# A change to a kernel

A Trainium2 kernel in raw Bass. Each change is traced through the code before it is run; then its result is given, and at the end why.

## The kernel

This version passes the check below. Parts that the changes do not touch are left out, as marked.

~~~python
import itertools
from contextlib import ExitStack
import concourse.bass as bass
from concourse import mybir
F32 = mybir.dt.float32
BF16 = mybir.dt.bfloat16
I32 = mybir.dt.int32
U8 = mybir.dt.uint8
ALU = mybir.AluOpType
ACT = mybir.ActivationFunctionType
AX = mybir.AxisListType
ds = bass.ds
P = 128
# ... lines 14 to 16 left out
NE = 16
# ... lines 18 to 25 left out
ROUTED = -(-((4 * NB * P + NE * (P - 1)) // P) // 8) * 8
# ... lines 27 to 31 left out
class Chain:
    def __init__(self, eng, sem, base=0):
        self.eng, self.sem, self.base, self.n = eng, sem, base, 0
    def __call__(self, ins):
        ins.then_inc(self.sem, 1)
        self.n += 1
        self.eng.wait_ge(self.sem, self.base + self.n)
# ... lines 39 to 57 left out
def each_of_four(eng, body):
    with eng.Fori(0, NB // 4) as j:
        for u in range(4):
            def part(view, u=u):
# ... lines 62 to 83 left out
def _build(nc, io, top):
    def sb(name, shape, dt=F32, at=None):
        return (at or top).enter_context(nc.sbuf_tensor(name, shape, dt))
    WEIGHTS = 20 * C * 2 * 176 + 16 * 2 * D + 6 * D
    bank = [top.enter_context(nc.psum_tensor(f"bank{i}", [P, 512], F32)) for i in range(8)]
# ... lines 89 to 94 left out
    ident = sb("ident", [P, P])
    ones = sb("ones", [P, P])
# ... lines 97 to 110 left out
    small, at = {"mask": sb("mask", [P, NB, P], U8), "l2_b2": sb("l2_b2", [18, D])}, 0
# ... lines 112 to 124 left out
    numbers = sb("numbers", [P, ROUTED])
    own_slot = sb("own_slot", [P, ROUTED])
# ... lines 127 to 134 left out
    MIDDLE = 7
    ctxT_loaded, pack_loaded, late_loaded, rest_loaded = (
        top.enter_context(nc.semaphore(n)) for n in ("ctxT_loaded", "pack_loaded", "late_loaded", "rest_loaded"))
# ... lines 138 to 159 left out
        gu, dn, _, _, shared_dn = moe_views(layer)
# ... lines 161 to 163 left out
    def carver(layer=None):
        names = [k for k, _ in PACKED]
        begin, end = (sum(n for _, n in PACKED[:names.index(k)]) for k in ("l0_gamma", "l1_router"))
        space, at, limit = (pack, [begin], end) if layer == 1 else (weights, [18 * (C * 2 * 128 + D)], WEIGHTS)
# ... lines 168 to 202 left out
    def setup_and_decay(measure, root, stats_ready, rooted, zeroed):
        with ExitStack() as st:
            sem = lambda n: nc.alloc_semaphore(f"l0a_{n}")
            x_in = [sem(f"x_in{i}") for i in range(4)]
            ctx_in = [sem(f"ctx_in{i}") for i in range(4)]
            (cleared, gates_ready, own, cw_ready, based, beta_added, sums_done, sumT_ready, in_done, inT_ready,
             s_done, s_copied, spread, summed, g_ready, x_ready, w_ready) = (
                sem(n) for n in ("cleared", "gates", "own", "cw", "based", "beta", "sums", "sumT", "in", "inT",
# ... lines 211 to 238 left out
            def _(act):
# ... lines 240 to 252 left out
                nc.scalar.copy(summary, bank[1][0:NB, D:2 * D]).then_inc(s_copied, 1)
            @block.gpsimd
            def _(pool):
                nc.gpsimd.memset(ident[:], 0.0).then_inc(cleared, 1)
                nc.gpsimd.memset(ones[:], 1.0).then_inc(cleared, 1)
                nc.gpsimd.memset(neg_half[:], -0.5).then_inc(cleared, 1)
                pool.iota(numbers_i[:], pattern=[[1, ROUTED]], base=0, channel_multiplier=0).then_inc(cleared, 1)
# ... lines 260 to 292 left out
            def _(dve):
# ... lines 294 to 309 left out
                dve.sem_inc(cw_ready, 1)
# ... lines 311 to 331 left out
                nc.vector.tensor_copy(sumT[:], bank[0][:, 0:32].rearrange("p (b c) -> p c b", c=C)).then_inc(sumT_ready, 1)
# ... lines 333 to 349 left out
                for b in range(NB):
                    dve.wait_ge(spread, b + 1)
                    nc.vector.tensor_tensor(xn[:, b, :], xn[:, b, :], bank[2 + b % 6][:, 0:D], ALU.add).then_inc(summed, 1)
# ... lines 353 to 394 left out
    def linear(measure, root, stats_ready, rooted, kept, blocked):
        with ExitStack() as st:
            sem = lambda n: nc.alloc_semaphore(f"l0f_{n}")
            normed, turned, xT_ready, y_ready, biased, added, own = (
                sem(n) for n in ("normed", "turned", "xT", "y", "biased", "added", "own"))
# ... lines 400 to 405 left out
            def _(pool):
                for b in range(NB):
                    pool.wait_ge(normed, b + 1)
# ... lines 409 to 415 left out
            def _(pe):
                def turn(b):
                    pe.wait_ge(normed, b + 1)
# ... lines 419 to 435 left out
            def _(act):
                def norm(b):
                    nc.scalar.activation(xn[:, b, :], x[:, b, :], ACT.Identity, bias=offset[:, b:b + 1],
                                         scale=rstd[:, b:b + 1]).then_inc(normed, 1)
# ... lines 440 to 466 left out
    def masked_attention(measure, root, stats_ready, rooted, kept, blocked):
        carve = carver(1)
        with ExitStack() as st:
            sem = lambda n: nc.alloc_semaphore(f"l1a_{n}")
            (normed, turned, xT_ready, s_ready, m_ready, shift_ready, exp_ready, e_turned, eT_ready, y_ready, own,
             factor_ready, added) = (sem(n) for n in ("normed", "turned", "xT", "s", "m", "shift", "exp", "et", "eT",
# ... lines 473 to 481 left out
            b_in, b_parted, b_own, b_out, b_back = (sem(n) for n in ("b_in", "b_part", "b_own", "b_out", "b_back"))
# ... lines 483 to 508 left out
            def _(pe):
                pe.wait_ge(ctxT_loaded, 16)
                def turn(b):
                    pe.wait_ge(normed, b + 1)
# ... lines 513 to 517 left out
                def scores(b):
# ... lines 519 to 525 left out
                def turn_e(b):
# ... lines 527 to 529 left out
                    nc.tensor.transpose(ET[b % 2][:, 0:P], e[:, b % 2, :], ident[:]).then_inc(e_turned, 1)
# ... lines 531 to 546 left out
            def _(act):
                def norm(b):
                    nc.scalar.activation(xn[:, b, :], x[:, b, :], ACT.Identity, bias=offset[:, b:b + 1],
                                         scale=rstd[:, b:b + 1]).then_inc(normed, 1)
# ... lines 551 to 619 left out
    def many_heads(tiles, scattered):
        H, HD, G, W, N = 32, 8, 4, 32, 8
        carve = carver()
        with ExitStack() as st:
            sem = lambda n: nc.alloc_semaphore(f"l2a_{n}")
            (normed, turned, xT_ready, p_ready, squared, sum_ready, root_ready, scaled, qk_turned, q_spread, k_ready,
             vp_ready, v_ready, s_ready, e_ready, pv_done, pvT_ready, turned_back, i_ready, o_ready, added, own,
             pool_own, tri_ready, sel_ready, cnt_copied, placed, route_own, mask_ready, row_added, var_ready, rstd_ready, mean_ready, l_ready, r_normed, cleared) = (
                sem(n) for n in ("normed", "turned", "xT", "p", "sq", "sum", "root", "scaled", "qkt", "q", "k", "vp",
# ... lines 629 to 631 left out
            ready = [sem(f"ready{u}") for u in range(2)]
# ... lines 633 to 652 left out
            spare = pack_span("l0_beta", "l0_bout")
            spare2 = pack_span("l0_scale", "l0_bias")
            per_token = lambda a: a.rearrange("p (t e) -> p t e", t=NB)
            rt = dict(rep=per_token(spare[:, 0:NB * PAD]), row=spare[:, NB * PAD:(PAD + 2) * NB].rearrange(
                "p (i t) -> p i t", i=2), prob=per_token(spare2[:, 0:NB * PAD]), before=spare2[:, NB * PAD:NB * PAD + P],
                sel=carve([P, NB, NE]), acc=carve([P, NE * MIDDLE]), go_on=carve([P, NE * MIDDLE]), tiles=tiles,
# ... lines 659 to 677 left out
            def _(pool):
# ... lines 679 to 698 left out
                def scatter(t, i):
                    if (t, i) == (0, 0):
                        pool.wait_ge(placed, 2)
# ... lines 702 to 734 left out
            def _(pe):
                def small_results_taken(b):
                    if there(b - 3):
                        pe.wait_ge(l_ready, b - 2)
# ... lines 739 to 747 left out
                def scores(b, c):
# ... lines 749 to 771 left out
                def turn_qk(b):
# ... lines 773 to 777 left out
                    for i in range(2):
                        for c in range(C):
                            at = i * D + c * P
# ... lines 781 to 787 left out
                def turn_x(b):
# ... lines 789 to 794 left out
                    if there(b + 3):
                        pe.wait_ge(normed, b + 4)
# ... lines 797 to 805 left out
                def project_v(b):
# ... lines 807 to 809 left out
                    if b == count_in:
                        chosen = rt["sel"][:, 0:MIDDLE]
                        pe.wait_ge(tri_ready, 2)
                        pe.wait_ge(sel_ready, 1)
                        nc.tensor.matmul(T[:, D + NE:D + NE + n_counts], rt["before"], flat(chosen), start=True,
                                         stop=True)
# ... lines 816 to 848 left out
            def _(act):
# ... lines 850 to 869 left out
                def copy_v(b):
# ... lines 871 to 878 left out
                    if there(b - 3):
                        nc.scalar.activation(second_logits[:, b - 3, :], T[:, D:D + NE], ACT.Exp, scale=-1.0
                                             ).then_inc(l_ready, 1)
# ... lines 882 to 902 left out
            def _(dve):
# ... lines 904 to 916 left out
                def moments(side, b, at):
                    nc.vector.bn_stats(stats[:, b, :], x[:, b, :]).then_inc(mean_ready, 1)
                    dve.wait_ge(mean_ready, next(means))
                    nc.vector.bn_aggr(mv[:, side, b, :], stats[:, b, :]).then_inc(mean_ready, 1)
                    dve.wait_ge(mean_ready, next(means))
                    return nc.vector.tensor_scalar(vv[:, at % 2, side:side + 1], mv[:, side, b, 1:2], LN_EPS, None,
                                                   ALU.add)
                def norm(b):
                    if b >= 2:
                        dve.wait_ge(turned, b - 1)
                    nc.vector.tensor_scalar(xs[:, b % 2, :], x[:, b, :], mv[:, 0, b, 0:1], rr[:, b % 2, 0:1],
                                            ALU.subtract, ALU.mult).then_inc(normed, 1)
# ... lines 929 to 958 left out
                def finish(b):
# ... lines 960 to 963 left out
                    nc.vector.tensor_tensor(o[:].rearrange("p (c k) d -> p k c d", c=C),
                                            each[:, :, 0:HD].rearrange("p (k c) d -> p k c d", c=C),
                                            inv[:].rearrange("p (k c) -> p k c", c=C).unsqueeze(3)
                                            .broadcast_to([P, 4 * G, C, HD]), ALU.mult).then_inc(o_ready, 1)
# ... lines 968 to 971 left out
                def choosing():
                    dve.wait_ge(l_ready, MIDDLE)
                    yield from sigmoid_scores(route_step, rt, 0, MIDDLE)
                    yield from choose(2, dve, route_step, rt, 0, MIDDLE, sel_ready)
                def placing():
                    dve.wait_ge(l_ready, count_in - 2)
# ... lines 978 to 982 left out
                choice, placement = choosing(), placing()
# ... lines 984 to 1029 left out
    def channel_heads(rt, scattered):
        H, HD, L = 8, 16, D
        G, N, AHEAD, SB, TB = 4, 8, 14, 3, 3
        carve = carver()
        with ExitStack() as st:
            sem = lambda n: nc.alloc_semaphore(f"l3a_{n}")
            (factors, normed, k_ready, v_ready, s_ready, m_ready, m_turned, xm_ready, st_ready, e_ready, pv_done,
             pv_copied, o_turned, i_ready, o_ready, back, added, mask_ready, cleared, own, measured, var_ready,
             rooted, r_normed, r_turned, rx_ready, l_ready, l_taken, tri_ready, marked, sel_ready, counted, cnt_copied,
             route_own, placed, pool_own, *fin) = (
                sem(n) for n in ("f", "normed", "k", "v", "s", "m", "mt", "xm", "st", "e", "pv", "pvc", "ot", "i", "o",
# ... lines 1041 to 1078 left out
            def _(pool):
# ... lines 1080 to 1098 left out
                for part in (FIRST_TWO, REST):
                    nc.gpsimd.tensor_tensor(rstd[:, part], var[:, 1, part], neg_half[:, part], ALU.pow).then_inc(fin[2], 1)
                make_before(pool, rt, tri_ready)
                nc.gpsimd.tensor_copy(xn_wide[:, :, D + 4:D + 8], token_rows[:]).then_inc(marked, 1)
                nc.gpsimd.memset(rt["order"][:], 1.0).then_inc(marked, 1)
                pool.wait_ge(marked, 2)
                for i in range(2):
                    sign = 1 - 2 * i
                    nc.gpsimd.affine_select(out=rt["order"][:, i], in_=rt["order"][:, i], compare_op=ALU.is_gt, fill=0.0,
                                            base=0, pattern=[[sign, 4], [-sign, 4]], channel_multiplier=0
                                            ).then_inc(marked, 1)
                pool.wait_ge(marked, 4)
# ... lines 1111 to 1126 left out
                def scatter(t, i):
                    if i == 0 and t in (0, FIRST):
                        pool.wait_ge(placed, 2 if t == 0 else 4)
# ... lines 1130 to 1147 left out
            def _(pe):
# ... lines 1149 to 1158 left out
                def logits(r):
# ... lines 1160 to 1163 left out
                    last.then_inc(l_ready, 1)
                def count(g):
                    chosen = rt["sel"][:, slice(*groups[g])]
                    n = NE * (groups[g][1] - groups[g][0])
                    pe.wait_ge(tri_ready, 2)
                    pe.wait_ge(sel_ready, g + 1)
                    nc.tensor.matmul(T[:, L + NE:L + NE + n], rt["before"][:], flat(chosen), start=True, stop=True)
                    nc.tensor.matmul(T[:, L + NE + n:L + NE + 2 * n].rearrange("p (e t) -> p e t", e=NE), ones[:],
                                     chosen.rearrange("p t e -> p e t"), start=True, stop=True).then_inc(counted, 1)
# ... lines 1173 to 1210 left out
                def pair(t):
                    queries = [divmod(s, N) for s in (t + AHEAD, t + AHEAD + 1) if s < N * NB]
                    keys = [divmod(k, N) for k in (t, t + 1) if 0 <= k < N * NB]
                    for bs, ns in queries:
                        if ns == 0:
                            pe.wait_ge(normed, 2 * (bs + 1))
# ... lines 1217 to 1269 left out
            def _(act):
                def norm(b):
                    for j in range(2):
                        nc.scalar.activation(xh[b % 2][:, j, :], x[:, b, :], ACT.Identity, bias=nm[:, j, b:b + 1],
                                             scale=rs[:, j, b:b + 1]).then_inc(normed, 1)
# ... lines 1275 to 1277 left out
                for t, b, n in steps():
# ... lines 1279 to 1289 left out
                    if n == 1 and there(b - 3):
                        act.wait_ge(l_ready, b - 2)
                        if b in count_in:
                            act.wait_ge(counted, count_in.index(b) + 1)
# ... lines 1294 to 1304 left out
                    if n == 7 and there(b - 2):
                        act.wait_ge(r_turned, b - 1)
                        if b >= 4:
                            act.wait_ge(l_ready, b - 3)
                        nc.scalar.copy(flat(xT[:, b % 2]), T[:, L:2 * L]).then_inc(rx_ready, 1)
            @block.vector
            def _(dve):
# ... lines 1312 to 1319 left out
                for i, part in enumerate((FIRST_TWO, REST)):
# ... lines 1321 to 1324 left out
                    nc.vector.tensor_tensor(nm[:, 1, part], rs[:, 1, part], nmean[:, part], ALU.mult).then_inc(factors, 1)
                dve.wait_ge(cleared, 4)
                def peaks(s):
# ... lines 1328 to 1332 left out
                    at = HD + 32 * g
# ... lines 1334 to 1344 left out
                def divide(b):
# ... lines 1346 to 1351 left out
                    for j in range(2):
                        own_rows = slice(HD * j, HD * j + HD)
                        nc.vector.tensor_tensor(
                            o[:].rearrange("p (k w) -> p k w", w=32)[:, :, own_rows],
                            T[:, j * L:(j + 1) * L].rearrange("p (k w) -> p k w", w=32)[:, :, own_rows],
                            inv[:, j].unsqueeze(2).broadcast_to([P, 2 * G, HD]), ALU.mult).then_inc(o_ready, 1)
# ... lines 1358 to 1366 left out
                def placing(g):
                    n = NE * (groups[g][1] - groups[g][0])
                    counts = rt["pairs"][:, 0:2 * n]
                    dve.wait_ge(counted, g + 1)
# ... lines 1371 to 1416 left out
        rt = {name: carve(shape) for name, shape in (
            ("scores", [P, 2 * NB * PAD]), ("row", [P, 2, NB]), ("sel", [P, NB, NE]), ("acc", [P, NE * NB]),
            ("go_on", [P, NE * NB]), ("tiles", [P, 3, NE]), ("before", [P, P]))}
# ... lines 1420 to 1474 left out
    def choose(layer, dve, step, rt, t0, t1, sel_ready):
        k, n, sl = MOE[layer]["k"], t1 - t0, slice(t0, t1)
        prob, rep = rt["prob"], rt["rep"]
        for i in range(t0, t1):
            nc.vector.max(best[:, i, :], prob[:, i, 0:NE]).then_inc(step.sem, 1)
# ... lines 1480 to 1482 left out
        dve.wait_ge(step.sem, step.base + step.n)
        step(nc.vector.memset(best[:, sl, k:8], FILL))
        for i in range(t0, t1):
            nc.vector.match_replace(rep[:, i, :], best[:, i, :], prob[:, i, :], TAKEN).then_inc(step.sem, 1)
# ... lines 1487 to 1489 left out
        dve.wait_ge(step.sem, step.base + step.n)
        step(nc.vector.tensor_scalar(rt["sel"][:, sl], rep[:, sl, 0:NE], TAKEN, None, ALU.is_equal))
        dve.sem_inc(sel_ready, 1)
        yield
    def share_out(layer, step, rt, t0, t1):
        n, sl = t1 - t0, slice(t0, t1)
        total, w = rt["row"][:, 0, sl], comb[:, sl, 0:NE]
        score = rt["lg"][:, sl, 0:NE] if layer == 3 else rt["prob"][:, sl, 0:NE]
        step(nc.vector.tensor_tensor(w, rt["sel"][:, sl], score, ALU.mult))
        step(nc.vector.tensor_reduce(total, w, AX.X, ALU.add))
# ... lines 1500 to 1507 left out
        step(nc.vector.tensor_tensor(w, w, total.unsqueeze(2).broadcast_to([P, n, NE]), ALU.mult))
        yield
    def place_tokens(layer, dve, step, rt, t0, t1, counted, PRE, CNT, placed):
        k = MOE[layer]["k"]
        n, sl = t1 - t0, slice(t0, t1)
        acc, go_on = (rt[a][:, 0:NE * n].rearrange("p (e t) -> p e t", e=NE) for a in ("acc", "go_on"))
        base = rt["tiles"][:, 2, :]
# ... lines 1515 to 1518 left out
        dve.wait_ge(*counted)
        step(nc.vector.tensor_tensor_scan(flat(acc), flat(go_on), flat(CNT), 0.0, ALU.mult, ALU.add))
        step(nc.vector.tensor_tensor(slot[:, sl], PRE, base.unsqueeze(1).broadcast_to([P, n, NE]), ALU.add))
# ... lines 1522 to 1525 left out
        step(nc.vector.tensor_tensor(slot[:, sl], slot[:, sl], rt["sel"][:, sl], ALU.mult))
        yield
        for t in range(t0, t1):
            nc.vector.max(best[:, t, :], slot[:, t, :]).then_inc(step.sem, 1)
            if (t - t0) % 4 == 3:
                yield
        step.n += n
        dve.wait_ge(step.sem, step.base + step.n)
# ... lines 1534 to 1545 stand in the diff
                                     numbers[:, 0:NB].unsqueeze(1).broadcast_to([P, NE, NB]), ALU.is_gt))
        yield
# ... lines 1548 to 1572 stand in the diff
        yield
    def weigh_rows(layer, dve, step, rt):
        hit = rt["acc"].rearrange("p (t e) -> p t e", e=NE)
        for i in range(MOE[layer]["k"]):
            step(nc.vector.tensor_tensor(hit, slot[:], best[:, :, i:i + 1].broadcast_to([P, NB, NE]), ALU.is_equal))
            step(nc.vector.tensor_tensor(hit, hit, comb[:, :, 0:NE], ALU.mult))
            step(nc.vector.tensor_reduce(weight[:, :, i], hit, AX.X, ALU.add))
            yield
    def shape_of(layer):
        m = MOE[layer]
        routed = (m["k"] * NB * P + NE * (P - 1)) // P
        routed += -routed % 8
        return m["k"], routed
    def make_before(pool, rt, tri_ready):
        nc.gpsimd.memset(rt["before"][:], 1.0).then_inc(tri_ready, 1)
        pool.wait_ge(tri_ready, 1)
        nc.gpsimd.affine_select(out=rt["before"][:], in_=rt["before"][:], compare_op=ALU.is_gt, fill=0.0, base=0,
                                pattern=[[1, P]], channel_multiplier=-1).then_inc(tri_ready, 1)
    def mixture(layer, rt, carve, t0, scattered, late=0):
        m = MOE[layer]
        I, parts = m["I"], m["parts"]
        k, total = shape_of(layer)
# ... lines 1595 to 1597 left out
        turns = total // U - 1
        fronted = layer > 1
        R = 17 if layer == 1 else 16
        router = small[f"l{layer}_router"]
        with ExitStack() as st:
            sem = lambda n: nc.alloc_semaphore(f"m{layer}_{n}")
            (turned, xT_ready, gu_ready, sg_ready, h_ready, h_turned, hT_ready, y_ready, y_copied, ones_ready) = (
                sem(n) for n in ("turned", "xT", "gu", "sg", "h", "ht", "hT", "y", "yc", "one"))
# ... lines 1606 to 1615 stand in the diff
            h = routed_space([P, 2, I])
            hT = routed_space([kp, 2, parts, P])
            xg2 = routed_space([P, U - 2, W])
            y = routed_space([P, U, D])
            found = routed_space([P, 2, 4])
            place = routed_space([P, 4])
            ones3 = sb(f"ones3{layer}", [3, P], BF16, st)
            block = st.enter_context(nc.Block(no_gpsimd_drain=True))
            GU, HT, Y, XT = bank[0:2], bank[2:4], bank[4:6], bank[6:8]
            xg = [xs_wide[:, 0:1], xs_wide[:, 1:2]] + [xg2[:, i:i + 1] for i in range(U - 2)]
            if layer == 2:
                gb = gbias[:].rearrange("p (e n) -> p e n", e=NE)
            E_I = m["E_I"]
            whole, rest = divmod(E_I, P)
            pieces = whole + (rest > 0)
            chunks = [(p, i) for p in range(NB // 2) for i in range(pieces)]
            sh_x = [xT[:].rearrange("p i c q -> p (i c q)"), row_space[:, 0:2 * D]]
            sh_x = [a.rearrange("p (c q) -> p c q", c=C) for a in sh_x]
# ... lines 1634 to 1640 stand in the diff
            groups, starts, count_at, pace = {1: (((0, 8), (8, NB)), (0, 10), (5, 14), 2),
                                              2: (((t0, NB),), (0,), (3,), 3), 3: (((t0, NB),), (0,), (1,), 4)}[layer]
            of_group = lambda g, at: bank[3][:, at:at + NE * (groups[g][1] - groups[g][0])]
            PRE = [of_group(g, 0).rearrange("p (t e) -> p t e", e=NE) for g in range(len(groups))]
            CNT = [of_group(g, D).rearrange("p (e t) -> p e t", e=NE) for g in range(len(groups))]
            ahead = NB // 2
            late_xT = row_space[:, 7 * D:8 * D].rearrange("p (c q) -> p c q", c=C)
            front_x = lambda b: xT[:, b % 2] if b < ahead else late_xT
            front_T = lambda b: bank[4 + b % 2] if b < ahead else bank[6]
            front_L = lambda b: bank[b % 2][:, 0:R] if b < ahead else bank[6][:, D:D + R]
# ... lines 1651 to 1678 left out
            def _(pool):
                if layer < 3:
                    make_before(pool, rt, tri_ready)
                if layer == 1:
                    nc.gpsimd.tensor_copy(xn_wide[:, :, D + 4:D + 8], token_rows[:]).then_inc(marked, 1)
                    pool.wait_ge(marked, 1)
                if layer == 1:
                    pool.wait_ge(zeroed, 16 * ZEROS)
                for t in range(t0 - late // k, NB):
                    if t in [g[0] for g in groups]:
                        pool.wait_ge(placed, 2 * [g[0] for g in groups].index(t) + 2)
# ... lines 1690 to 1700 left out
            def _(sp):
# ... lines 1702 to 1705 left out
                def load(n):
                    sp.reg_load(held, n.of(tile_block))
                    at = sp.snap(held, min_val=0, max_val=NE * NB - 1)
# ... lines 1709 to 1711 left out
                    sp.dma_start(xg[n.c % U], blocks[:, ds(at, 1)]).then_inc(loaded[n.c % U], 16)
                sp.wait_ge(tiles_listed, 1)
# ... lines 1714 to 1720 left out
            def _(pe):
                def route_turn(b):
                    pe.wait_ge(normed, b + 1)
                    if b > ahead:
                        pe.wait_ge(taken, b)
                    elif 2 <= b < ahead:
                        pe.wait_ge(f_xT, b - 1)
# ... lines 1728 to 1730 left out
                    last.then_inc(f_turned, 1)
                def logits(b):
                    pe.wait_ge(f_xT, b + 1)
                    if 2 <= b < ahead:
                        pe.wait_ge(taken, b - 1)
# ... lines 1736 to 1738 left out
                    last.then_inc(l_ready, 1)
                if not fronted:
# ... lines 1741 to 1745 left out
                    pe.wait_ge(taken, ahead)
# ... lines 1747 to 1756 left out
                def turn_looped_pair(j):
                    pe.wait_ge(sh_xT, j + (looped[0] + 1))
                    pe.wait_ge(staged, j + 1)
# ... lines 1760 to 1764 left out
                def shared_gate_up(n, j=None):
# ... lines 1766 to 1771 left out
                    for side in range(2):
                        at = side * E_I + i * P
                        if i < whole:
                            for c in range(C):
                                last = nc.tensor.matmul(out[:, side * D:(side + 1) * D], shared_gu[:, c, at:at + P],
                                                        xp[:, c, :], start=(c == 0), stop=(c == C - 1))
                        else:
                            for c in range(C):
                                for u in range(2):
                                    last = nc.tensor.matmul(
                                        out[u * rest:(u + 1) * rest, side * P:(side + 1) * P],
                                        shared_gu[:, c, at:at + rest], xp[:, c, u * P:(u + 1) * P], start=(c == 0),
                                        stop=(c == C - 1), tile_position=(0, u * rest))
                    last.then_inc(sh_gu, 1)
                def shared_down(n, j=None):
                    p, i = chunks[n]
                    pe.wait_ge(sh_h, n + 1 if j is None else j * pieces + (n + 1))
                    for u in range(2):
# ... lines 1790 to 1795 left out
                        else:
                            rows = slice(u * rest, (u + 1) * rest)
# ... lines 1798 to 1801 left out
                def count(g):
                    if layer < 3:
                        pe.wait_ge(tri_ready, 2)
                    pe.wait_ge(sel_ready, g + 1)
                    if g:
                        pe.wait_ge(placed, 2 * g)
                    chosen = rt["sel"][:, slice(*groups[g])]
                    nc.tensor.matmul(PRE[g].rearrange("p t e -> p (t e)"), rt["before"][:], flat(chosen), start=True,
                                     stop=True)
                    nc.tensor.matmul(CNT[g], ones[:], chosen.rearrange("p t e -> p e t"), start=True,
                                     stop=True).then_inc(counted, 1)
                turn_pair(0)
                for n in range(len(chunks) + 2):
# ... lines 1815 to 1821 left out
                                    shared_down(m - 2, j)
                        continue
                    if n < len(chunks):
                        shared_gate_up(n)
                        p, i = chunks[n]
                        if i == min(1, pieces - 1) and p + 1 < NB // 2:
                            turn_pair(p + 1)
                    if not fronted and n < NB - ahead:
# ... lines 1830 to 1835 stand in the diff
                        logits(ahead + n)
                pe.wait_ge(sh_added, NB)
                pe.wait_ge(tiles_listed, 1)
                held = [pe.alloc_register(f"expert{layer}_{i}") for i in range(4)]
                def fetch_expert(n):
                    pe.reg_load(held[n.c % 4], n.of(tile_expert))
                def expert(n):
                    return pe.snap(held[n.c % 4], min_val=0, max_val=NE - 1)
                def turn_x(n):
                    pe.wait_ge(loaded[n.c % U], n.count_dma())
                    for c in range(C):
                        last = nc.tensor.transpose(XT[n.c % 2][:, c * P:(c + 1) * P],
                                                   xg[n.c % U][:, 0, c * P:(c + 1) * P], ident[:])
# ... lines 1849 to 1858 left out
                def turn_h(n):
                    pe.wait_ge(h_ready, n.count())
                    for i in range(parts):
                        last = nc.tensor.transpose(HT[n.c % 2][0:kp, i * P:(i + 1) * P],
                                                   h[:, n.c % 2, i * kp:(i + 1) * kp], ident[:])
# ... lines 1864 to 1871 left out
                def step(n):
                    if n.there():
                        turn_x(n)
                    if (n - 1).there():
                        gate_up(n - 1, expert(n - 1))
                    if n.there():
                        fetch_expert(n)
                    if (n - 2).there():
                        turn_h(n - 2)
                    if (n - 3).there():
                        down(n - 3, expert(n - 3))
                each_step(pe, step)
            @block.scalar
            def _(act):
                lg = rt["lg"]
                def front_copy(b):
                    act.wait_ge(f_turned, b + 1)
                    if b >= 2:
                        act.wait_ge(l_ready, b - 1 if b < ahead else b)
                    nc.scalar.copy(flat(front_x(b)), front_T(b)[:, 0:D]).then_inc(f_xT, 1)
                def exps(g):
                    act.wait_ge(to_act, g + 1)
                    of = slice(*groups[g])
                    nc.scalar.activation(rt["prob"][:, of, 0:NE], rt["prob"][:, of, 0:NE], ACT.Exp).then_inc(act_done, 1)
                    nc.scalar.activation(rt["row"][:, 1, of], lg[:, of, NE], ACT.Exp, scale=-1.0).then_inc(act_done, 1)
                for b in range(ahead) if not fronted else ():
                    front_copy(b)
                if not fronted:
                    act.wait_ge(l_ready, ahead)
# ... lines 1901 to 1920 left out
                for n in range(len(chunks)):
# ... lines 1922 to 1925 left out
                    if p in looped and i == 0:
                        if p > looped[0]:
                            act.wait_ge(sh_turned, p + 1)
                        nc.scalar.copy(stage, xn[:, 2 * p + 2:2 * p + 4]).then_inc(staged, 1)
# ... lines 1930 to 1945 left out
                def step(n):
                    for part, n in ((copy_x, n), (route_gate, n - 1), (copy_h, n - 2)):
                        if n.there():
                            part(n)
                each_step(act, step)
            @block.vector
            def _(dve):
                nc.vector.memset(ones3[:], 1.0).then_inc(ones_ready, 1)
                dve.sem_inc(y_copied, 2)
                step = Chain(dve, route_own)
# ... lines 1956 to 1960 left out
                def take_logits(b):
                    dve.wait_ge(l_ready, b + 1)
                    nc.vector.tensor_copy(lg[:, b, :], front_L(b)).then_inc(taken, 1)
                def below_largest(g):
                    of, n = slice(*groups[g]), groups[g][1] - groups[g][0]
                    dve.wait_ge(taken, groups[g][1])
                    step(nc.vector.tensor_reduce(row[:, 0, of], lg[:, of, 0:NE], AX.X, ALU.max))
                    nc.vector.tensor_tensor(prob[:, of, 0:NE], lg[:, of, 0:NE],
                                            row[:, 0, of].unsqueeze(2).broadcast_to([P, n, NE]),
                                            ALU.subtract).then_inc(to_act, 1)
                for b in range(NB) if not fronted else ():
                    nc.vector.tensor_scalar(xn[:, b, :], x[:, b, :], nmean[:, b:b + 1], rstd[:, b:b + 1], ALU.add,
                                            ALU.mult).then_inc(normed, 1)
                    if 2 <= b < ahead + 2:
                        take_logits(b - 2)
                if not fronted:
                    dve.wait_ge(normed, NB)
                    below_largest(0)
                def scores(g):
                    if layer == 1:
                        of, n = slice(*groups[g]), groups[g][1] - groups[g][0]
                        dve.wait_ge(act_done, 2 * g + 2)
# ... lines 1983 to 1986 left out
                        step(nc.vector.tensor_reduce(row[:, 0, of], prob[:, of, 0:NE], AX.X, ALU.add))
                        step(nc.vector.reciprocal(row[:, 0, of], row[:, 0, of]))
                        step(nc.vector.tensor_tensor(prob[:, of, 0:NE], prob[:, of, 0:NE],
                                                     row[:, 0, of].unsqueeze(2).broadcast_to([P, n, NE]), ALU.mult))
# ... lines 1991 to 1996 left out
                    if layer == 2:
                        yield from sigmoid_scores(step, rt, t0, NB)
                    else:
                        yield from bias_scores(step, rt, t0, NB)
                        yield from best_groups(step, rt, t0, NB)
                def choosing(g):
                    yield from scores(g)
                    yield from choose(layer, dve, step, rt, *groups[g], sel_ready)
                def placing(g):
# ... lines 2006 to 2015 stand in the diff
                    wide = D if i < whole else P
                    dve.wait_ge(sh_gated, n + 1)
                    up = s_GU[n % 3][:, wide:2 * wide]
                    part = sh_h4[:, n % ring, 0:wide]
                    if layer == 2:
                        nc.vector.scalar_tensor_tensor(part, up, small["l2_sb"][:, C + i:C + i + 1], part, ALU.add,
                                                       ALU.mult).then_inc(sh_h, 1)
                    else:
                        nc.vector.tensor_tensor(part, part, up, ALU.mult).then_inc(sh_h, 1)
# ... lines 2025 to 2032 left out
                if layer == 3:
                    for _ in choice[0]:
                        pass
                for n in range(len(chunks) + 3):
# ... lines 2037 to 2039 left out
                    if not fronted and 1 <= n <= NB - ahead:
# ... lines 2041 to 2043 left out
                    if not fronted and n == NB - ahead:
                        below_largest(1)
                    g = sum(n >= start for start in starts) - 1
                    for _ in range(pace):
                        next(choice[g] if n < count_at[g] else placement[g], None)
                    if n + 1 == count_at[g]:
                        for _ in choice[g]:
                            pass
# ... lines 2052 to 2058 stand in the diff
                def hidden(n):
                    dve.wait_ge(sg_ready, n.count())
                    nc.vector.tensor_tensor(h[:, n.c % 2, :], h[:, n.c % 2, :], GU[n.c % 2][:, I:2 * I],
                                            ALU.mult).then_inc(h_ready, 1)
                def copy_y(n):
                    dve.wait_ge(y_ready, n.count())
                    if n.j is not None or n.c >= U:
                        dve.wait_ge(stored[n.c % U], n.count_dma(0))
                    nc.vector.tensor_copy(y[:, n.c % U, :], Y[n.c % 2][:, 0:D]).then_inc(y_copied, 1)
                def pick(n):
                    dve.wait_ge(loaded[n.c % U], n.count_dma())
                    marks = xg[n.c % U][:, 0, D:W]
                    nc.vector.scalar_tensor_tensor(found[:, n.c % 2, :], marks[:, 0:4], n.of(own_slot), marks[:, 4:8],
                                                   ALU.is_equal, ALU.mult).then_inc(picked, 1)
                def add_up(n):
                    dve.wait_ge(picked, n.count())
                    nc.vector.tensor_reduce(place[:, n.c % 4:n.c % 4 + 1], found[:, n.c % 2, :], AX.X,
# ... lines 2076 to 2081 left out
                def tile_step(n):
                    for part, n in ((hidden, n - 1), (pick, n - 1), (copy_y, n - 3), (add_up, n - 1), (put, n - 3)):
                        if n.there():
                            part(n)
# ... lines 2086 to 2088 left out
    def combine(layer):
        n = shape_of(layer)[0]
        sets = 4 if layer == 2 else NB
        with ExitStack() as st:
            sem = lambda n: nc.alloc_semaphore(f"c{layer}_{n}")
# ... lines 2094 to 2100 left out
            if layer == 2:
                E = MOE[layer]["E"]
                cT = carve([E, 2, P])
                c_turned, cT_ready, b_ready, b_added = (sem(n) for n in ("ct", "cT", "b", "ba"))
                CT, BIAS = bank[4:6], bank[6:8]
                @block.tensor
                def _(pe):
                    def turn(t):
                        nc.tensor.transpose(CT[t % 2][0:E, 0:P], comb[:, t, 0:E], ident[:]).then_inc(c_turned, 1)
# ... lines 2110 to 2123 left out
            ready = [sem(f"ready{i}") for i in range(sets)]
            added = sem("added")
# ... lines 2126 to 2162 left out
            rt["tiles"] = pack_span("l0_beta", "l0_bout")[:, 2 * D - 3 * NE:2 * D].rearrange("p (i e) -> p i e", i=3)
            scattered = nc.alloc_semaphore("scattered2")
            many_heads(rt["tiles"], scattered)
# ... lines 2166 to 2174 left out
    def front():
        with nc.cleanup_on_exit():
            measured, rooted, mean_own, stats_ready = (
                nc.alloc_semaphore(n) for n in ("measured", "rooted", "mean_own", "stats_ready"))
# ... lines 2179 to 2270 left out
~~~

## The check

Each version is built for the chip and then run in the instruction-level simulator with its race detector on. The run must end, and the outputs must be finite and agree with the reference within bounds. A version can fail by a data race, a semaphore race, a deadlock, NaN or inf, wrong values, a read of memory that it has not written, or a refusal by the build. The simulator fills memory that was never written with NaN and refuses most reads of bytes that still belong to an earlier tile. The race detector takes semaphore waits and drains, with what follows from them, as order. Queue order serves between TensorE's matmuls and transposes, except in the row-tile case below; on another engine it does not order a compute instruction's write after an earlier compute instruction's read, whatever the distance. It also counts as data races, when nothing orders them, two engines on one PSUM bank and 32-partition quadrant, reads included; two matmuls from different row tiles of one tiling mode into one bank and quadrant; and two Pool instructions in which different Q7 cores both read or both write the same 16 partitions, the cores being counted from each operand's start partition. A wait on an engine's compute instruction covers its earlier compute instructions. Most reads of SBUF or PSUM bytes last written under another tensor's name are refused, padding included.

## Change 1, to the kernel above

~~~diff
--- before.py
+++ after.py
@@ -1534,12 +1534,10 @@
         nc.vector.tensor_scalar(row_in[:, sl, 0:k], best[:, sl, 0:k], -1.0, None, ALU.add).then_inc(placed, 1)
         nc.vector.tensor_scalar(xn_wide[:, sl, D:D + 4], best[:, sl, 0:4], TAG * layer, None, ALU.add).then_inc(placed, 1)
         yield
-    def list_tiles(layer, dve, step, rt):
+    def rank_experts(layer, dve, step, rt):
         routed = shape_of(layer)[1]
         count, cum, spare = (rt["tiles"][:, i, :] for i in range(3))
-        big = rt["scores"][:, 0:8 * routed].rearrange("p (e n) -> p e n", e=8)
         go_on = rt["go_on"].rearrange("p (e t) -> p e t", e=NE)
-        mine, owner = own_slot[:, 0:routed], rt["owner"][:, 0:routed]
         step(nc.vector.tensor_tensor(cum, spare, expert_base[:], ALU.subtract))
         step(nc.vector.tensor_scalar(cum, cum, 1.0 / P, None, ALU.mult))
         step(nc.vector.tensor_tensor(go_on, cum.unsqueeze(2).broadcast_to([P, NE, NB]),
@@ -1548,25 +1546,26 @@
         step(nc.vector.tensor_reduce(count, go_on, AX.X, ALU.add))
         step(nc.vector.tensor_tensor_scan(cum, ones[:, 0:NE], count, 0.0, ALU.mult, ALU.add))
         step(nc.vector.tensor_scalar(spare, count, -1.0, float(NB), ALU.mult, ALU.add))
-        step(nc.vector.tensor_copy(mine, numbers[:, 0:routed]))
-        step(nc.vector.memset(owner, 0.0))
         yield
-        for h in range(2):
-            e = slice(8 * h, 8 * h + 8)
-            part = rt["part"][:, 0:routed]
-            step(nc.vector.tensor_tensor(big, numbers[:, 0:routed].unsqueeze(1).broadcast_to([P, 8, routed]),
-                                         cum[:, e].unsqueeze(2).broadcast_to([P, 8, routed]), ALU.is_ge))
-            yield
-            step(nc.vector.tensor_reduce(part, big.rearrange("p e n -> p n e"), AX.X, ALU.add))
-            step(nc.vector.tensor_tensor(owner, owner, part, ALU.add))
-            yield
-            step(nc.vector.tensor_tensor(big, big, spare[:, e].unsqueeze(2).broadcast_to([P, 8, routed]), ALU.mult))
-            yield
-            step(nc.vector.tensor_reduce(part, big.rearrange("p e n -> p n e"), AX.X, ALU.add))
-            step(nc.vector.tensor_tensor(mine, mine, part, ALU.add))
-            yield
-        step(nc.vector.tensor_scalar(owner, owner, NE - 1.0, None, ALU.min))
+        own_column, column, past = ranks_of(rt)
+        step(nc.vector.tensor_tensor(own_column, rt["tiles"][0:NE, 1:3, :],
+                                     ident[0:NE, 0:NE].unsqueeze(1).broadcast_to([NE, 2, NE]), ALU.mult))
+        step(nc.vector.tensor_reduce(column, own_column, AX.X, ALU.add))
+        step(nc.vector.tensor_scalar(past[:, 0, 0:routed], numbers[0:NE, 0:routed], column[:, 0:1], None, ALU.is_ge))
+        step(nc.vector.tensor_scalar(past[:, 1, 0:routed], numbers[0:NE, 0:routed], column[:, 0:1], column[:, 1:2],
+                                     ALU.is_ge, ALU.mult))
+    def ranks_of(rt):
+        big = rt["scores"][0:NE, :]
+        at = 2 * NE
+        return (big[:, 0:at].rearrange("p (i e) -> p i e", i=2), big[:, at:at + 2],
+                big[:, at + 2:at + 2 + 2 * ROUTED].rearrange("p (i n) -> p i n", i=2))
+    def list_tiles(layer, dve, step, rt, LIST):
+        routed = shape_of(layer)[1]
+        mine, owner = own_slot[:, 0:routed], rt["owner"][:, 0:routed]
+        step(nc.vector.tensor_scalar(owner[0:1], LIST[0:1, 0, 0:routed], NE - 1.0, None, ALU.min))
+        step(nc.vector.tensor_tensor(mine, numbers[:, 0:routed], LIST[:, 1, 0:routed], ALU.add))
         step(nc.vector.tensor_scalar(mine, mine, NE * NB - 1.0, None, ALU.min))
+        yield
         step(nc.vector.tensor_copy(tile_expert[:, 0:routed], owner[0:1]))
         step(nc.vector.tensor_copy(tile_block[:, 0:routed], mine[0:1]))
         step(nc.vector.tensor_scalar(mine, mine, float(P), lanes[:, layer:layer + 1], ALU.mult, ALU.add))
@@ -1606,10 +1605,14 @@
             loaded = [sem(f"loaded{i}") for i in range(U)]
             stored = [sem(f"stored{i}") for i in range(U)]
             picked, totalled, places = (sem(n) for n in ("picked", "totalled", "places"))
-            (normed, f_turned, f_xT, l_ready, taken, to_act, act_done, route_own, sel_ready, counted, tri_ready,
-             marked, placed, tiles_listed) = (
-                sem(n) for n in ("normed", "f_turned", "f_xT", "l", "taken", "ta", "act", "r_own", "sel", "counted",
-                                 "tri", "marked", "placed", "tiles"))
+            ranked, listed = sem("ranked"), sem("listed")
+            list_at = {1: 40, 2: 11, 3: 6}[layer]
+            LIST = bank[6][:, 0:2 * ROUTED].rearrange("p (i n) -> p i n", i=2)
+            route_own, sel_ready, counted, tri_ready, placed, tiles_listed = (
+                sem(n) for n in ("r_own", "sel", "counted", "tri", "placed", "tiles"))
+            normed, f_turned, f_xT, l_ready, taken, to_act, act_done, marked = (
+                None if fronted else sem(n)
+                for n in ("normed", "f_turned", "f_xT", "l", "taken", "ta", "act", "marked"))
             (sh_turned, sh_xT, sh_gu, sh_gated, sh_h, sh_used, sh_added, sh_based) = (
                 sem(n) for n in ("s_turned", "s_xT", "s_gu", "s_gated", "s_h", "s_used", "s_added", "s_based"))
             routed_space = {1: lambda: carver(1), 2: lambda: carve, 3: carver}[layer]()
@@ -1634,7 +1637,7 @@
             ring = 3 if layer == 1 else 4
             sh_sets = 1 if layer == 1 else 2
             looped = range(3, NB // 2 - 1) if layer == 1 else range(0)
-            staged = sem("staged")
+            staged = None if fronted else sem("staged")
             stage = row_space[:, 0:2 * D].rearrange("p (u d) -> p u d", u=2)
             sh_h4 = row_space[:, 2 * D:(2 + ring) * D].rearrange("p (r q) -> p r q", r=ring)
             s_GU, s_XT, s_Y = bank[0:3], bank[7], bank[4:6]
@@ -1830,6 +1833,9 @@
                         route_turn(ahead + n)
                     if n in count_at:
                         count(count_at.index(n))
+                    if n == list_at:
+                        pe.wait_ge(ranked, 1)
+                        nc.tensor.matmul(LIST, ones[0:NE, :], ranks_of(rt)[2], start=True, stop=True).then_inc(listed, 1)
                     if n >= 2:
                         shared_down(n - 2)
                     if not fronted and n < NB - ahead:
@@ -2006,10 +2012,15 @@
                     yield from place_tokens(layer, dve, step, rt, *groups[g], (counted, g + 1), PRE[g], CNT[g], placed)
                     yield from share_out(layer, step, rt, *groups[g])
                     if g == len(groups) - 1:
-                        yield from list_tiles(layer, dve, step, rt)
-                        if layer == 1:
-                            yield from weigh_rows(layer, dve, step, rt)
-                        dve.sem_inc(tiles_listed, 1)
+                        yield from rank_experts(layer, dve, step, rt)
+                        dve.sem_inc(ranked, 1)
+                def listing():
+                    dve.wait_ge(listed, 1)
+                    yield from list_tiles(layer, dve, step, rt, LIST)
+                    if layer == 1:
+                        yield from weigh_rows(layer, dve, step, rt)
+                    dve.sem_inc(tiles_listed, 1)
+                lists = listing()
                 choice, placement = ([part(g) for g in range(len(groups))] for part in (choosing, placing))
                 def shared_hidden(n):
                     p, i = chunks[n]
@@ -2052,7 +2063,13 @@
                     if n + 1 in starts:
                         for _ in placement[g]:
                             pass
-                for _ in placement[-1]:
+                    if n >= list_at:
+                        for _ in range(pace):
+                            next(lists, None)
+                    if n + 1 == list_at:
+                        for _ in placement[-1]:
+                            pass
+                for _ in lists:
                     pass
                 for _ in weigh_rows(layer, dve, step, rt) if layer > 1 else ():
                     pass
~~~

### Trace

1. The hunks, in the diff's order.
- `list_tiles` splits. `rank_experts` writes `rt["tiles"]`, then a 16-partition scratch in `rt["scores"]`. `ranks_of` gives that scratch's views. The new `list_tiles` reads PSUM `LIST` and writes `owner[0:1]`, `own_slot`, `tile_expert` and `tile_block`.
- Semaphores `ranked` and `listed` are new. Constants `list_at` = 40, 11, 6 and `LIST = bank[6][:, 0:2 * ROUTED]` are new. Eight semaphores become `None` when `fronted`.
- `staged` also becomes `None` when `fronted`.
- PE gains one matmul into `LIST` at `n == list_at`.
- On DVE, `placing` ends with `ranked`. `listing` waits for `listed`, and ends with `tiles_listed`.
- The DVE loop drains `placement[-1]` at `n + 1 == list_at`, then steps `lists`, and drains it after the loop.

2. Sizes. `groups` has (0, 8) and (8, NB), and `ahead = NB // 2`; NB = 16 fits every printed use. `ROUTED` is then ceil((8192 + 2032) / 128) = 80, already a multiple of 8. `LIST` is 160 fp32, 640 bytes of a 2 KiB bank. The scratch is 32 + 2 + 160 = 194 columns. The old `big` took 8 * routed of the same tensor, at least 640 for a k = 4 layer. For a k = 2 layer routed is 48 and `big` took 384. The views fit.

3. Does the new arithmetic give the old lists? `tiles[0:NE, 1:3, :]` is (cum, spare) by expert. Times `ident`, only entry e survives on partition e, so the reduce gives `column[e] = (cum[e], spare[e])`. This needs the counts to be alike on all partitions: `CNT[g]` is `ones` against `chosen`, so each partition holds the same totals. `past[e,0,n] = n >= cum[e]` and `past[e,1,n] = (n >= cum[e]) * spare[e]`. The matmul with `ones[0:NE, :]` sums 16 experts onto all 128 partitions. The old `owner` and `mine` were those same sums, made in two halves of 8. The min at NE - 1 and at NE * NB - 1 remain. Values are small integers. The lists agree.

4. Operand legality. The matmul is lhsT [16, 128], rhs [16, 2, 80], out [128, 2, 80] in one bank, with fp32 operands. DVE reads `LIST` as its only PSUM tensor in each instruction. Scalars `column[:, 0:1]` and `column[:, 1:2]` are fp32 [16, 1], starting on partition 0 like the tensor. `rt["scores"][0:NE, :]` is two-dimensional, as its old slice was. Legal.

5. Who writes what the matmul reads? `rank_experts` writes only `0:routed` of each row of `past`, while `ranks_of(rt)[2]` covers all 80 columns. For a layer with k = 2, columns 48..79 come from earlier contents. Can that fault? The results in `LIST[:, :, routed:]` are never read, so values do not spread; the matmul sums over partitions, not columns. Whether the bytes were written depends on `rt["scores"]`. One printed carve gives `scores` as `[P, 2 * NB * PAD]`, the size of two per-token arrays, consistent with `rep` and `prob`, and `match_replace` fills `rep[:, i, :]` in full. The lines that view `scores` as `prob` and `rep` and the MOE table are left out, so that layer's tail stays open. This is a residual risk, not a finding.

6. Order into the matmul. Every scratch write is a `step(...)`, which waits for its own completion. After the last, the generator ends and `dve.sem_inc(ranked, 1)` follows. PE does `pe.wait_ge(ranked, 1)` before the matmul. `.then_inc(listed, 1)` sits on the matmul itself, which the Trainium skill's PSUM page requires for a completion signal, and DVE waits `listed` before its first `LIST` read. Ordered both ways.

7. Bank 6 neighbours. The shared expert uses `s_GU, s_XT, s_Y = bank[0:3], bank[7], bank[4:6]`, and counts use bank 3. In layer 1 `front_T` and `front_L` use bank 6 for b >= 8, issued for n < 8. ACT's copy increments `f_xT`, which `logits` awaits. DVE's `taken` is awaited in `below_largest(1)`, and `ranked` comes after that on DVE. Later `XT = bank[6:8]` is written only after `pe.wait_ge(tiles_listed, 1)`, which DVE posts after its stepped reads. No two engines share bank 6 unordered, and its K = 16 row tile meets no other matmul in flight.

8. Does PE reach `n == list_at`? PE runs `range(len(chunks) + 2)` and skips looped trips by `continue`. Layer 1: `count_at` has 14, which must come before the looped pairs 3..6, starting at 3 * pieces, so pieces >= 5. With 5 there are 40 chunks; looped trips are 15..34, and n = 40 is the first tail trip, in range 0..41. With 6 pieces, looped trips would be 18..41 and 40 would be skipped, a deadlock. E_I is left out; 14 as the last trip before 15 fits 5. Layer 2: `l2_sb[:, C + i]` places the up bias after C gate columns, which fits pieces = C = 2, so 16 chunks, and 11 is reached. Layer 3: at least 8 chunks, so 6 is reached.

9. Could DVE and PE wait on each other? At DVE trip `list_at - 1`, for layer 2 trip 10, shared work lags PE: DVE runs three trips beyond the chunks, PE two. PE has issued gate-up for 11 and downs through 8 before its `ranked` wait. DVE needs `counted` from trip 3, already issued. DVE drains placement without needing PE's trip 11 and posts `ranked`. At DVE trip 11 `lists` waits `listed`, which PE can now issue. `lists` then completes within the loop and posts `tiles_listed`; PE, at `sh_added` and `tiles_listed`, is released after that. No cycle.

10. The `None` semaphores. In printed code `normed`, `f_turned`, `f_xT`, `l_ready`, `taken`, `to_act` and `act_done` are used under `not fronted`, or in functions called there; `scores` uses `act_done` under `layer == 1`. `marked` is under `layer == 1`, and `staged` serves `looped`, empty above layer 1. Nine go in each of two layers and two come in each of three, so the total falls by 12.

11. Narrowed `owner`. It is now written on partition 0 alone. Its printed reader is `tile_expert` from `owner[0:1]`. `own_slot`, which `pick` reads on all partitions, still gets all 128. Layer 1's `weigh_rows` still precedes `tiles_listed`, and layers 2 and 3 still run it after. Nothing is lost.

12. Weighing. The riskiest new access is the matmul's read of `past` and write of bank 6; `pe.wait_ge(ranked, 1)` closes its order and the later `tiles_listed` wait protects its result. What remains is the unwritten-tail question of step 5 and the unseen piece count of layer 1. The forecast is that the version passes.

Verdict before the run: it passes the check (chance of passing: 80 in 100).

### Result

The version deadlocked.

~~~text
DeadlockException: Deadlock detected!
simulate(): machine quiescent with 35 timeline(s) still parked — deadlock:
  core 0 I-1842: parked on SemWait { wait: SyncWait { sync_type: semaphore, id: 118, ant_name: Some("m1_yc"), wait_mode: sem_ge_imm, wait_value: Some(3), wait_reg: None }, receive_overhead_ns: 8 }
  core 0 I-2250: parked on SemWait { wait: SyncWait { sync_type: semaphore, id: 138, ant_name: Some("m1_tiles"), wait_mode: sem_ge_imm, wait_value: Some(1), wait_reg: None }, receive_overhead_ns: 0 }
  core 0 I-2773: parked on SemWait { wait: SyncWait { sync_type: semaphore, id: 151, ant_name: Some("m1_s_h"), wait_mode: sem_ge_imm, wait_value: Some(42), wait_reg: None }, receive_overhead_ns: 29 }
  core 0 I-3429: parked on SemWait { wait: SyncWait { sync_type: semaphore, id: 149, ant_name: Some("m1_s_gu"), wait_mode: sem_ge_imm, wait_value: Some(45), wait_reg: None }, receive_overhead_ns: 4 }
  core 0 I-3856: parked on SemWait { wait: SyncWait { sync_type: semaphore, id: 132, ant_name: Some("m1_listed"), wait_mode: sem_ge_imm, wait_value: Some(1), wait_reg: None }, receive_overhead_ns: 7 }
[cut]
~~~

## Trying a fix

Step 8 named this fault for six pieces. `m1_s_gu` >= 45 is chunk 44, beyond five pieces' 40, and PE's `m1_s_h` >= 42 is `shared_down(41)`. So trip 40 was skipped, leaving `m1_listed` at 0. The matmul needs trip 42, the first after the loop.

~~~diff
--- before.py
+++ after.py
@@ -1607,5 +1607,5 @@
             picked, totalled, places = (sem(n) for n in ("picked", "totalled", "places"))
             ranked, listed = sem("ranked"), sem("listed")
-            list_at = {1: 40, 2: 11, 3: 6}[layer]
+            list_at = {1: 42, 2: 11, 3: 6}[layer]
             LIST = bank[6][:, 0:2 * ROUTED].rearrange("p (i n) -> p i n", i=2)
             route_own, sel_ready, counted, tri_ready, placed, tiles_listed = (
~~~

DVE posts `ranked` at the end of trip 41, needing nothing from PE's trip 42. PE then issues the matmul there, and DVE waits for `listed` in its trip 42, so no cycle remains. The semaphore and space totals stay the same. The risks are a fault that the stop in layer 1 hid: the unwritten tail of `past` in a layer with fewer tiles, or the piece counts of layers 2 and 3. These weigh little. Chance of passing: 82 in 100.

The patched version passed the check.

The run confirms that trip 42 is one PE emits; it does not prove the left-out skip condition, and the patched version was not run on a chip. The patch cures the fault and keeps the whole change. "needs trip 42" is too narrow: by the code any trip that PE emits will do, if DVE can post `ranked` without work that PE issues after it, such as a later unrolled trip. "at the end of trip 41" is the latest point for `ranked`; stepping from trip 14, it is likely earlier.

## Why change 1 failed

A wait whose only increment is never emitted cannot end. The rule comes from the code: `then_inc(listed, 1)` hangs on one Python trip, and a trip that takes `continue` emits nothing after it. Before the change DVE made the lists alone and posted `tiles_listed`, with no PE trip in between. A chip would hang too, as the Trainium skill's hang page says of unsatisfiable waits (not run).

The trace in hindsight. Step 8 went wrong. It worked out that with six pieces "40 would be skipped, a deadlock", then settled on five because "14 as the last trip before 15 fits 5". But 14 also lies before 18, so that constant excludes neither.

The printed `WEIGHTS = 20 * C * 2 * 176 + 16 * 2 * D + 6 * D` points to six. It reads as 16 routed experts of width 176 with two down parts each, plus a shared expert four times as wide: 704 = 5 * 128 + 64, which is six pieces and matches `6 * D`. That line names no layer, so this is an inference; the messages from layer 1 bear it out. The `rest` branch, which puts two blocks of `rest` partitions in one output, fits 64.

Step 9 tried the mutual wait only for layer 2 and closed "No cycle" for all; layer 1 had the looped trips. The tail columns left open in step 5 are also in the patched version, which met no error there. Step 2 misread the formula of `ROUTED`, without effect: the code floors 10224 / 128 to 79 and then rounds up to a multiple of 8, which is 80.

To carry over. When an instruction is hung on one trip number of an unrolled loop that skips some trips with `continue`, compute the skipped range for each layer and check that the trip lies outside it; where the sizes are left out, the question stays open. A constant that fits two piece counts decides neither.
